# A change to a kernel

A Trainium2 kernel in raw Bass. Each change is traced through the code before it is run; then its result is given, and at the end why.

## The inputs

From the reference program:

~~~python
kernel_name = 'mk_gnn_preln_d2_gnn_r32_6c996a'
~~~

The reference program's inputs, by name, type and shape:

~~~text
x: float32 [50000, 160]
src: int32 [25000]
dst: int32 [25000]
edge_attr_16: float32 [25000, 16]
edge_attr_3: float32 [25000, 3]
edge_attr_4: float32 [25000, 4]
edge_attr_64: float32 [25000, 64]
node_vec1: float32 [50000, 1]
L0_gnn_gamma_s: float32 [64]
L0_gnn_beta_s: float32 [64]
L0_gnn_gamma_v: float32 [32]
L0_gnn_Ws_src: float32 [64, 64]
L0_gnn_Wv_src: float32 [32, 32]
L0_gnn_Ws_dst: float32 [64, 64]
L0_gnn_Wv_dst: float32 [32, 32]
L0_gnn_W_rbf: float32 [16, 224]
L0_gnn_W_alpha: float32 [96, 64]
L0_gnn_alpha_dot: float32 [1, 4, 16]
L0_gnn_Ws_val: float32 [96, 64]
L0_gnn_Wv_val: float32 [128, 32]
L0_gnn_Wg: float32 [64, 32]
L0_gnn_w2_ss: float32 [64]
L0_gnn_w2_sv: float32 [64]
L0_gnn_w2_vs: float32 [32]
L0_gnn_w2_vv0: float32 [32]
L0_gnn_w2_vv1: float32 [32]
L0_gnn_Ws_vlin: float32 [96, 64]
L0_gnn_Wv_vlin: float32 [128, 32]
L0_gnn_Wps: float32 [64, 64]
L0_gnn_Wpv: float32 [32, 32]
L1_gnn_ln1_w0: float32 [64]
L1_gnn_ln1_b0: float32 [64]
L1_gnn_ln1_w1: float32 [32]
L1_gnn_ln2_w0: float32 [64]
L1_gnn_ln2_b0: float32 [64]
L1_gnn_ln2_w1: float32 [32]
L1_gnn_msrc_ws: float32 [64, 64]
L1_gnn_msrc_wv: float32 [32, 32]
L1_gnn_mdst_ws: float32 [64, 64]
L1_gnn_mdst_bs: float32 [64]
L1_gnn_mdst_wv: float32 [32, 32]
L1_gnn_rw1: float32 [64, 64]
L1_gnn_rb1: float32 [64]
L1_gnn_rg1: float32 [64]
L1_gnn_rbe1: float32 [64]
L1_gnn_rw2: float32 [64, 64]
L1_gnn_rb2: float32 [64]
L1_gnn_rg2: float32 [64]
L1_gnn_rbe2: float32 [64]
L1_gnn_rw3: float32 [64, 224]
L1_gnn_roff: float32 [224]
L1_gnn_lin_ws: float32 [96, 128]
L1_gnn_lin_bs: float32 [128]
L1_gnn_lin_wv: float32 [128, 32]
L1_gnn_alpha_dot: float32 [8, 8]
L1_gnn_proj_ws: float32 [64, 64]
L1_gnn_proj_bs: float32 [64]
L1_gnn_proj_wv: float32 [32, 32]
L1_gnn_f1_ws: float32 [64, 192]
L1_gnn_f1_bs: float32 [192]
L1_gnn_f1_wv: float32 [32, 64]
L1_gnn_f2_ws: float32 [128, 64]
L1_gnn_f2_bs: float32 [64]
L1_gnn_f2_wv: float32 [64, 32]
~~~

## The kernel

This version passes the check below. Parts that the changes do not touch are left out, as marked.

~~~python
# ... lines 1 to 4 stand in the diff
F32 = mybir.dt.float32
I32 = mybir.dt.int32
U32 = mybir.dt.uint32
ALU = mybir.AluOpType
ACT = mybir.ActivationFunctionType
AX_X = mybir.AxisListType.X
P = 128
C0, C1 = 64, 32
CV = 3 * C1
D = C0 + CV
WN = 2 * C0 + 3 * C1
EG = 4
NG = 8
FG = 4
RING = 2
EPS = 1e-5
# ... lines 21 to 38 left out
    for name, (rows, cols) in table.items():
# ... lines 40 to 44 left out
class Tick:
    def __init__(self, eng, sem, step=0, per_step=0, before=0):
        self.eng, self.sem, self.step, self.per_step, self.before = eng, sem, step, per_step, before
        self.n = 0
    def mark(self, instruction):
        instruction.then_inc(self.sem, 1)
        self.n += 1
        return self.n
    def wait(self, n):
        self.eng.wait_ge(self.sem, self.step * self.per_step + (self.before + n))
    def link(self, instruction):
        self.wait(self.mark(instruction))
    def done(self):
        self.wait(self.n)
    def close(self):
        assert self.n == self.per_step, (self.n, self.per_step)
def spread(ap, shape):
    return ap.to_broadcast(shape)
def straight(pieces):
    for _ in pieces:
        pass
def link(t, instruction):
    n = t.mark(instruction)
    yield
    t.wait(n)
# ... lines 70 to 80 left out
        last = nc.vector.scalar_tensor_tensor(var, tmp[1], 1.0 / n, tmp[2], ALU.mult, ALU.add)
    else:
        yield from link(t, nc.vector.tensor_tensor(tmp[1], tmp[1], n, ALU.mult))
        last = nc.vector.tensor_tensor(var, tmp[1], tmp[2], ALU.add)
    yield from link(t, last)
MOMENTS = 6
def rsqrt(nc, t, y, v, tmp, ready):
    yield from link(t, nc.vector.tensor_scalar(y.bitcast(I32), v.bitcast(I32), -0.5, RSQRT_SEED, ALU.mult, ALU.add))
    for n in range(3):
        yield from link(t, nc.vector.tensor_tensor(tmp, y, y, ALU.mult))
        yield from link(t, nc.vector.scalar_tensor_tensor(tmp, tmp, -0.5, v, ALU.mult, ALU.mult))
        step = nc.vector.scalar_tensor_tensor(y, tmp, 1.5, y, ALU.add, ALU.mult)
        if n < 2:
            yield from link(t, step)
    step.then_inc(ready, 1)
RSQRT = 9
def prepare(nc, io, w, flags, T):
    with ExitStack() as ctx:
        sem = lambda n: ctx.enter_context(nc.semaphore(n))
        loaded, vec, pe_done = sem("prep_loaded"), sem("prep_vec"), sem("prep_pe")
# ... lines 101 to 108 left out
            def _(sp):
                sp.dma_start(w["t_all"], io["w_all"]).then_inc(loaded, 16)
                sp.dma_start(w["t_l0"], io["w_l0"]).then_inc(loaded, 16)
                sp.dma_start(w["t_l1"], io["w_l1"]).then_inc(loaded, 16)
                sp.dma_start(w["t_ff"], io["w_ff"]).then_inc(loaded, 16)
                sp.dma_start(flags["src"][:, 0:T], io["src"]).then_inc(loaded, 16)
                sp.dma_start(flags["dst"][:, 0:T], io["dst"]).then_inc(loaded, 16)
                sp.dma_start(y_in[:], io["attr4"]).then_inc(loaded, 16)
            @block.tensor
            def _(pe):
                pe.wait_ge(loaded, N_IN)
                for n, l in enumerate((a, b)):
                    for k in range(3):
                        last = nc.tensor.matmul(ps[0:1, n, 0:D], l[f"beta{k}"], l[f"in{k}"], start=(k == 0), stop=(k == 2))
                last.then_inc(pe_done, 1)
                nc.tensor.matmul(ps[:, 2, 0:C1], a["svT"], a["wg"], start=True, stop=True).then_inc(pe_done, 1)
                pe.wait_ge(vec, 4)
                nc.tensor.matmul(ps[0:65, 0, 0:256], c["b0"], c["s"], start=True, stop=True).then_inc(pe_done, 1)
# ... lines 127 to 140 left out
                t.mark(v.tensor_copy(a["first"][0:64, C1 + 128:], ps[0:64, 2, 0:C1]))
                t.link(v.tensor_copy(a["second"][96:128, 128:160], ps[96:128, 2, 0:C1]))
# ... lines 143 to 172 left out
                t.mark(v.tensor_scalar(flags["first"][:], dstf[:], dstf[:, 0:1], None, ALU.is_equal))
                t.link(v.tensor_scalar(flags["last"][:], dstf[:], dstf[:, T - 1:T], None, ALU.is_equal))
                t.link(v.tensor_tensor(flags["mid"][:], flags["first"][:], flags["last"][:], ALU.max))
                t.link(v.tensor_scalar(flags["mid"][:], flags["mid"][:], -1.0, 1.0, ALU.mult, ALU.add))
                t.link(v.tensor_tensor(end[:], flags["first"][:], flags["last"][:], ALU.mult))
                t.link(v.tensor_tensor(flags["last"][:], flags["last"][:], end[:], ALU.subtract))
# ... lines 179 to 184 left out
def nodes(nc, io, w, N_STEPS):
    with ExitStack() as ctx:
        sb = lambda n, s: ctx.enter_context(nc.sbuf_tensor(n, s, F32))
        sem = lambda n: ctx.enter_context(nc.semaphore(n))
# ... lines 189 to 193 left out
        stats = sb("n_stats", [P, NG, 6])
        stat2 = sb("n_stat2", [P, 2, NG, 6])
        mean, negm, var = sb("n_mean", [P, NG]), sb("n_negm", [P, NG]), sb("n_var", [P, NG])
        mean2, var2 = sb("n_mean2", [P, NG]), sb("n_var2", [P, NG])
# ... lines 198 to 200 left out
        tmp = sb("n_tmp", [P, 4, 3 * NG])
        x_in = [sem("n_x_in0"), sem("n_x_in1")]
        vec, filled, fill_out = sem("n_vec"), sem("n_filled"), sem("n_fill_out")
        negm_ready, u_ready, gv_ready = sem("n_negm_ready"), sem("n_u_ready"), sem("n_gv_ready")
        r_ready, out_ready = sem("n_r_ready"), sem("n_out_ready")
# ... lines 206 to 212 left out
        with nc.Block() as block:
            @block.sync
            def _(sp):
                def load(step, b):
                    sp.dma_start(x[:, b], xs[step]).then_inc(x_in[b], 16)
                def store(step):
                    sp.wait_ge(out_ready, step + 1)
                    sp.dma_start(x1s[step], x1[:]).then_inc(x1_out, 16)
                    sp.wait_ge(gv_ready, step + 1)
                    sp.dma_start(gs[step], g[:]).then_inc(g_out, 16)
                    sp.dma_start(aggs[step], fill[:]).then_inc(fill_out, 16)
# ... lines 224 to 286 left out
            def _(act):
                with act.Fori(0, PAIRS) as i:
                    for b in range(2):
                        act_step(act, 2 * i + b, b)
                if ODD:
                    act_step(act, N_STEPS - 1, 0)
            @block.vector
            def _(dve):
                for j in range(NG):
                    nc.vector.tensor_copy(fill[:, j], w["l1"]["fill"]).then_inc(filled, 1)
                with dve.Fori(0, PAIRS) as i:
                    for b in range(2):
# ... lines 299 to 412 stand in the diff
    STEPS = T // EG
# ... lines 414 to 416 left out
    K = 2 * EG
    l = w[("l0", "l1")[layer]]
    table = io[("g", "x1")[layer]]
    RADK = (16, 65)[layer]
    mrow = w[f"mrow{layer}"]
    with ExitStack() as ctx:
        name = lambda n: f"e{layer}_{n}"
        sb = lambda n, s, dt=F32: ctx.enter_context(nc.sbuf_tensor(name(n), s, dt))
        pb = lambda n, s: ctx.enter_context(nc.psum_tensor(name(n), s, F32))
        sem = lambda n: ctx.enter_context(nc.semaphore(name(n)))
        rows = sb("rows", [P, K, D])
        index = sb("index", [P, K], I32)
        yg = sb("yg", [P, 3 * EG, 6])
        rad_in = sb("rad_in", [RADK, EG * P])
# ... lines 431 to 447 left out
            stats = sb("stats", [P, K, 6])
            stat2 = sb("stat2", [P, 2, K, 6])
            mean, negm, var = sb("mean", [P, K]), sb("negm", [P, K]), sb("var", [P, K])
            mean2, var2 = sb("mean2", [P, 2, K]), sb("var2", [P, 2, K])
            share = sb("share", [P, 2 * K])
# ... lines 453 to 455 left out
            r_ready = sem("r_ready")
# ... lines 457 to 461 left out
        vec, zeroed, gate_pe = sem("vec"), sem("zeroed"), sem("gate_pe")
# ... lines 463 to 493 left out
                def load(g):
                    if layer == 0:
                        sp.dma_start(rad_in[:], io["attr16"][:, bass.ds(g * (EG * P), EG * P)]).then_inc(rad_ready, 16)
                    else:
                        sp.dma_start(rad_in[0:64], io["rad"][:, bass.ds(g * (EG * P), EG * P)]).then_inc(rad_ready, 16)
# ... lines 499 to 549 left out
                        last = nc.tensor.transpose(tp[0:m, slot, c * P:(c + 1) * P], src[:, cuts[c]:cuts[c + 1]], w["ident"])
# ... lines 551 to 563 left out
                        nc.tensor.matmul(o[:, 0:D], flags["ones"][0:1, :], mrow, start=False, stop=True)
                        last = nc.tensor.matmul(o[:, D:D + WN], rad_in[:, j * P:(j + 1) * P], l["rad"], start=True, stop=True)
# ... lines 566 to 568 left out
                        nc.tensor.matmul(o[:, 0:B0], T0, l["first"], start=True, stop=True)
                        nc.tensor.matmul(o[:, S0:B0 + CV], T1, l["second"], start=False, stop=True, skip_group_check=True)
                        if layer == 1:
                            nc.tensor.matmul(o[:, S0:B0], flags["ones"][0:1, :], l["sbias"], start=False, stop=True,
                                             skip_group_check=True)
# ... lines 574 to 597 left out
                def move(g, j, kind, n, slot):
                    cols = (2 if kind == "C" else 3) * P
                    act.wait_ge(tp_ready[kind], EG * g + j + 1 + EG)
                    act.wait_ge(mm_ready[kind], EG * g + j + 1)
                    nc.scalar.copy(turned[:, KINDS.index(kind), j % RING, 0:cols], tp[:, slot, 0:cols]).then_inc(tp_moved, 1)
# ... lines 603 to 688 left out
                    def __init__(self, t, acc, o, cols, at, outs):
                        self.t, self.acc, self.o, self.cols, self.y, self.outs = t, acc, o, cols, yg[:, at], outs
# ... lines 691 to 888 left out
        sb = lambda n, s, dt=F32: ctx.enter_context(nc.sbuf_tensor(name(n), s, dt))
        sem = lambda n: ctx.enter_context(nc.semaphore(name(n)))
# ... lines 891 to 893 left out
        wide = sb("wide", [P, 2 * H, P])
# ... lines 895 to 897 left out
        part = sb("part", [P, 2, 2, H])
# ... lines 899 to 902 left out
        vec, wide_ready, turned_ready = sem("vec"), sem("wide_ready"), sem("turned_ready")
# ... lines 904 to 907 left out
            def _(pe):
                for n in range(3):
                    pe.wait_ge(wide_ready, n + 1)
                    src, out = (keys, keys_t) if n == 0 else (wide, turned)
                    for k in range(2 if n == 0 else 2 * H):
                        last = nc.tensor.transpose(out[:, k], src[:, k], w["ident"])
                    last.then_inc(turned_ready, 1)
            @block.scalar
            def _(act):
                act.wait_ge(shifted, 1)
                nc.scalar.activation(logits[:].rearrange("p t h -> p (t h)"), fwd[:].rearrange("p t h -> p (t h)"),
                                     ACT.Exp).then_inc(exp_ready, 1)
# ... lines 920 to 986 left out
def scatter(nc, io, w, flags, T, layer, vals, alpha):
    H = (4, 8)[layer]
    STEPS = T // EG
    l = w[("l0", "l1")[layer]]
    table = io[("x1", "agg")[layer]]
    with ExitStack() as ctx:
        name = lambda n: f"a{layer}_{n}"
        sb = lambda n, s, dt=F32: ctx.enter_context(nc.sbuf_tensor(name(n), s, dt))
        pb = lambda n, s: ctx.enter_context(nc.psum_tensor(name(n), s, F32))
        sem = lambda n: ctx.enter_context(nc.semaphore(name(n)))
        weighted = sb("weighted", [P, EG, D])
        sums = sb("sums", [P, EG, D])
# ... lines 999 to 1002 left out
        rows = sb("rows", [P, EG, D])
        tp, out = pb("tp", [P, RING, 512]), pb("out", [P, RING, 512])
        vec, zeroed, sum_ready, tp_ready = sem("vec"), sem("zeroed"), sem("sum_ready"), sem("tp_ready")
        tp_moved, out_ready, row_ready = sem("tp_moved"), sem("out_ready"), sem("row_ready")
        index_ready, pool_gate = sem("index_ready"), sem("pool_gate")
# ... lines 1008 to 1014 stand in the diff
                    pool.wait_ge(s, value)
                    pool.sem_inc(pool_gate, 1)
                bound = pool.to_reg(io["rows"] - 1)
                with pool.Fori(0, STEPS) as g:
                    for j in range(EG):
                        hold(written[j], 16 * g)
                        nc.gpsimd.tensor_copy(index[:, j:j + 1], flags["row"][:, bass.ds(g * EG + j, 1)]).then_inc(index_ready, 1)
# ... lines 1022 to 1035 left out
            def _(pe):
                pe.sem_inc(tp_ready, EG)
                def turn(i, j, src):
                    pe.wait_ge(tp_moved, i + 1)
                    for c, (a, b) in enumerate(((0, 128), (128, 160))):
                        last = nc.tensor.transpose(tp[0:b - a, j % RING, c * P:(c + 1) * P], src[:, a:b], w["ident"])
                    last.then_inc(tp_ready, 1)
# ... lines 1043 to 1045 left out
                def project(i, j):
                    pe.wait_ge(tp_moved, i + 1 + RING)
                    pe.wait_ge(row_ready, i + 1)
                    nc.tensor.matmul(out[:, j % RING, 0:D], turned[:, j % RING, 0:P], l["p0"], start=True, stop=False)
                    nc.tensor.matmul(out[:, j % RING, 0:D], turned[0:32, j % RING, P:2 * P], l["p1"],
# ... lines 1051 to 1060 stand in the diff
                project(tiles - 1, EG - 1)
                pe.wait_ge(row_ready, tiles - 1 + RING)
                nc.tensor.matmul(out[:, 0, 256:256 + D], flags["tt"][:], sums[:, EG - 1], start=True, stop=True).then_inc(tails_ready, 1)
# ... lines 1064 to 1067 left out
            def _(act):
                act.sem_inc(tp_moved, RING)
                act.sem_inc(row_ready, RING)
                def move(i, j):
                    act.wait_ge(tp_ready, i + 1 + EG)
                    nc.scalar.copy(turned[:, j % RING], tp[:, j % RING, 0:2 * P]).then_inc(tp_moved, 1)
                def keep(i, j, uses):
                    act.wait_ge(out_ready, i + 1)
                    act.wait_ge(written[j], 16 * uses)
# ... lines 1077 to 1086 stand in the diff
                    keep(tiles - EG + j, j, STEPS - 1)
                move(tiles, 0)
                keep(tiles, 0, STEPS)
            @block.vector
            def _(dve):
                v = nc.vector
                for q in range(RING):
# ... lines 1094 to 1100 stand in the diff
                    t.mark(v.tensor_copy(same[:], flags["same"][:, step]))
                    t.mark(v.tensor_tensor(weighted[:].rearrange("p j (h c) -> p j h c", h=H),
                                           vals[:, step, :].rearrange("p j (h c) -> p j h c", h=H),
                                           alpha[:, step, :].unsqueeze(3).to_broadcast([P, EG, H, D // H]), ALU.mult))
                    t.done()
                    t.close()
                    for j in range(EG):
                        if j:
                            dve.wait_ge(sum_ready, EG * g + j)
# ... lines 1110 to 1115 stand in the diff
    N2 = 2 * FG
    c = w["ff"]
    FN = FG * P
    with ExitStack() as ctx:
        sb = lambda n, s, dt=F32: ctx.enter_context(nc.sbuf_tensor("f_" + n, s, dt))
        pb = lambda n, s: ctx.enter_context(nc.psum_tensor("f_" + n, s, F32))
        sem = lambda n: ctx.enter_context(nc.semaphore("f_" + n))
# ... lines 1123 to 1126 left out
        stats, stat2 = sb("stats", [P, N2, 6]), sb("stat2", [P, 2, N2, 6])
        mean, negm, var = sb("mean", [P, N2]), sb("negm", [P, N2]), sb("var", [P, N2])
        share = sb("share", [P, 2 * N2])
        mean2, var2 = sb("mean2", [P, 2, N2]), sb("var2", [P, 2, N2])
        r, r2, tmp = sb("r", [P, N2]), sb("r2", [P, 2, N2]), sb("tmp", [P, 4, 2 * N2])
# ... lines 1132 to 1138 left out
        x_in, o_out = [sem("x_in0"), sem("x_in1")], [sem("o_out0"), sem("o_out1")]
        vec, negm_ready, u_ready, r_ready, y_ready = sem("vec"), sem("negm_ready"), sem("u_ready"), sem("r_ready"), sem("y_ready")
        scale_ready, ns_ready, nv_ready, res_ready = sem("scale_ready"), sem("ns_ready"), sem("nv_ready"), sem("res_ready")
        s_turned, v_turned, s_moved, v_moved = sem("s_turned"), sem("v_turned"), sem("s_moved"), sem("v_moved")
        g_mm, hid_mm, fv_mm, hid_ready, gate_ready = sem("g_mm"), sem("hid_mm"), sem("fv_mm"), sem("hid_ready"), sem("gate_ready")
        f_ready, o_mm, o_ready, gate_pe, pool_gate = sem("f_ready"), sem("o_mm"), sem("o_ready"), sem("gate_pe"), sem("pool_gate")
        grp = lambda a: a.rearrange("(g p j) c -> g p j c", p=P, j=N2)
        xs, aggs, outs = grp(io["x1"]), grp(io["agg"]), grp(io["out"])
        a0s = io["a0"].rearrange("(g p j) c -> g p (j c)", p=P, j=N2)
        FRONT = N2 + MOMENTS + 1 + RSQRT + 2 * N2 + (MOMENTS + 1) + 3 + RSQRT + 1
        HALVES = 2 * STEPS
# ... lines 1150 to 1162 stand in the diff
                def load(s, b):
                    sp.dma_start(x[:, b], xs[s]).then_inc(x_in[b], 16)
                    sp.dma_start(agg[:, b], aggs[s]).then_inc(x_in[b], 16)
                    sp.dma_start(a0[:, b], a0s[s]).then_inc(x_in[b], 16)
# ... lines 1167 to 1182 stand in the diff
                    sp.wait_ge(o_out[slot], 16 * STEPS)
            @block.gpsimd
            def _(pool):
# ... lines 1186 to 1192 stand in the diff
                    nc.gpsimd.tensor_copy(a0_kept[:, b], a0[:, b])
                    nc.gpsimd.tensor_tensor(res[:, b], x[:, b], y[:, b], ALU.add).then_inc(res_ready, 1)
                steps(pool, step)
            @block.vector
            def _(dve):
                v = nc.vector
                flat = lambda a: a.rearrange("p a b -> p (a b)")
                def first_moments(t, n, b, nth):
# ... lines 1201 to 1210 stand in the diff
                        dve.wait_ge(u_ready, N2 * n + j + 1)
                        v.scalar_tensor_tensor(y[:, b, j], u[:, j], r[:, j:j + 1], agg[:, b, j],
                                               ALU.mult, ALU.add).then_inc(y_ready, 1)
                def sum_moments(t, n, b):
                    for j in range(N2):
                        dve.wait_ge(y_ready, N2 * n + j + 1)
# ... lines 1217 to 1236 stand in the diff
                    t.mark(v.tensor_copy(norm[:, b, :, C0], a0[:, b]))
                    t.close()
                    v.tensor_tensor(r2[:], r2[:], a0[:, b].unsqueeze(1).to_broadcast([P, 2, N2]), ALU.mult).then_inc(scale_ready, 1)
                def scalars(n, b):
                    dve.wait_ge(scale_ready, n + 1)
                    for j in range(N2):
                        v.tensor_scalar(norm[:, b, j, 0:C0], y[:, b, j, 0:C0], mean2[:, 0, j:j + 1], r2[:, 0, j:j + 1],
                                        ALU.subtract, ALU.mult).then_inc(ns_ready, 1)
                def gated(k, slot):
                    dve.wait_ge(fv_mm, k + 1)
                    dve.wait_ge(gate_ready, k + 1)
                    if not known(k, 0, 1):
                        dve.wait_ge(o_mm, FG * (k - 1))
# ... lines 1250 to 1314 stand in the diff
                    for part, ready, moved, rows, a, done in ((pS, ns_ready, s_moved, 65, 0, s_turned),
                                                              (pV, nv_ready, v_moved, CV, 65, v_turned)):
                        pe.wait_ge(ready, N2 * step + (h + 1) * FG)
                        pe.sem_inc(gate_pe, 1)
                        pe.wait_ge(moved, k)
                        pe.sem_inc(gate_pe, 1)
                        for j in range(FG):
                            last = nc.tensor.transpose(part[:, j * P:(j + 1) * P], norm[:, b, h * FG + j, a:a + rows], w["ident"])
                        last.then_inc(done, 1)
                def hidden(k, slot):
# ... lines 1325 to 1333 left out
                def output(k, slot):
                    pe.wait_ge(hid_ready, k + 1)
                    pe.wait_ge(f_ready, k + 1)
                    pe.wait_ge(o_ready, FG * k)
                    for j in range(FG):
                        at = slice(j * P, (j + 1) * P)
                        out = pO[:, j // 2, (j % 2) * D:(j % 2 + 1) * D]
                        nc.tensor.matmul(out[:, 0:C0], hid[:, slot, at], c["o"], start=True, stop=True)
# ... lines 1342 to 1351 stand in the diff
                    if back:
                        output(2 * s - 1, 1)
                steps(pe, step)
                hidden(HALVES - 1, 1)
# ... lines 1356 to 1358 left out
            def _(act):
                def move(k, slot):
                    act.wait_ge(s_turned, k + 1)
                    nc.scalar.copy(sT[:, slot], pS[:]).then_inc(s_moved, 1)
                    act.wait_ge(v_turned, k + 1)
# ... lines 1364 to 1375 stand in the diff
                    act.wait_ge(negm_ready, n + 1)
                    act.wait_ge(y_ready, N2 * n)
                    for j in range(N2):
                        nc.scalar.activation(u[:, j], x[:, b, j], ACT.Relu, bias=negm[:, j:j + 1]).then_inc(u_ready, 1)
                def vectors(n, b):
                    act.wait_ge(scale_ready, n + 1)
                    if not known(n, 0, 2):
                        act.wait_ge(v_turned, 2 * n - 2)
# ... lines 1384 to 1403 stand in the diff
        w = {}
        for key, table in (("all", W_ALL), ("l0", W0), ("l1", W1), ("ff", W2)):
# ... lines 1406 to 1416 left out
        flags["ones"] = sb("ones", [1, P])
        w["ones"] = flags["ones"]
# ... lines 1419 to 1425 stand in the diff
                logits = own.enter_context(nc.sbuf_tensor(f"logits{layer}", [P, T, H], F32))
                vals = own.enter_context(nc.sbuf_tensor(f"vals{layer}", [P, T, D], F32))
                edges(nc, io, w, flags, T, layer, vals, logits)
# ... lines 1429 to 1431 left out
def place(table, parts):
    at, cols = offsets(table)
    out = np.zeros((P, cols), np.float32)
    for name, pieces in parts.items():
        a, rows, n = at[name]
# ... lines 1437 to 1442 left out
def by_component(m, rows="cd", cols="dc", comps=(0, 1, 2)):
    C, K = m.shape
# ... lines 1445 to 1472 left out
def kernel(**inputs):
# ... lines 1474 to 1476 left out
    N, E = a["x"].shape[0], a["src"].shape[0]
    unit = P * max(NG, 2 * FG)
    N_ROWS = -(-N // unit) * unit
    T = -(-E // (P * EG)) * EG
    E_ROWS = P * T
# ... lines 1482 to 1485 left out
    def padded(m, rows, fill=0):
# ... lines 1487 to 1528 left out
    back = by_component(f2v, "dc", "cd")
# ... lines 1530 to 1543 left out
    io = {}
    for name, m in arrays.items():
        io[name] = nc.dram_tensor(f"in_{name}", m.shape, mybir.dt.from_np(m.dtype), kind="ExternalInput").ap()
    for name in ("x1", "g", "agg"):
        io[name] = nc.dram_tensor(f"table_{name}", (N_ROWS, D), F32).ap()
    io["rad"] = nc.dram_tensor("table_rad", (64, E_ROWS), F32).ap()
# ... lines 1550 to 1553 left out
~~~

## The check

Each version is built for the chip and then run in the instruction-level simulator with its race detector on. The run must end, and the outputs must be finite and agree with the reference within bounds. A version can fail by a data race, a semaphore race, a deadlock, NaN or inf, wrong values, a read of memory that it has not written, or a refusal by the build. The simulator fills memory that was never written with NaN and refuses most reads of bytes that still belong to an earlier tile.

## Change 1, to the kernel above

~~~diff
--- before.py
+++ after.py
@@ -1,4 +1,5 @@
 from contextlib import ExitStack
+from itertools import zip_longest
 import numpy as np
 import concourse.bass as bass
 from concourse import mybir
@@ -299,114 +300,84 @@
                         dve_step(dve, 2 * i + b, b, i)
                 if ODD:
                     dve_step(dve, N_STEPS - 1, 0, PAIRS)
-def radial(nc, io, w, T):
-    R = max(d for d in range(1, 15) if T % d == 0 and T // d > 2)
-    STEPS = T // R
-    l = w["l1"]
-    with ExitStack() as ctx:
+class Radial:
+    LN = EG + MOMENTS + 1 + RSQRT + 1
+    def __init__(self, nc, io, w, ctx, T):
+        self.nc, self.io, self.l, self.ident, self.groups = nc, io, w["l1"], w["ident"], T // EG
         sb = lambda n, s: ctx.enter_context(nc.sbuf_tensor("r_" + n, s, F32))
         pb = lambda n, s: ctx.enter_context(nc.psum_tensor("r_" + n, s, F32))
         sem = lambda n: ctx.enter_context(nc.semaphore("r_" + n))
         both = lambda f, n, *a: [f(f"{n}{i}", *a) for i in range(2)]
-        rad_in = sb("rad_in", [65, R * P])
-        h = [sb("h1", [65, R * P]), sb("h2", [64, R * P])]
-        z = both(sb, "z", [P, R, 64])
-        stats, tmp = sb("stats", [P, R, 6]), sb("tmp", [P, 4, R])
-        mean, var, factor = sb("mean", [P, R]), sb("var", [P, R]), sb("factor", [P, R])
-        hz = both(pb, "hz", [P, 1024])
-        zt = pb("zt", [64, 2048])
-        loaded, stored, vec, ones_ready, gate_pe = sem("loaded"), sem("stored"), sem("vec"), sem("ones_ready"), sem("gate_pe")
-        h_ready, r_ready, z_ready, zt_ready, ht_ready = (both(sem, n) for n in ("h_ready", "r_ready", "z_ready", "zt_ready", "ht_ready"))
-        part = lambda m, g: m[:, bass.ds(g * (R * P), R * P)]
-        LN = R + MOMENTS + 1 + RSQRT + 1
-        with nc.Block() as block:
-            @block.sync
-            def _(sp):
-                def load(g):
-                    sp.dma_start(rad_in[0:64], part(io["attr64"], g)).then_inc(loaded, 16)
-                def store(g):
-                    sp.wait_ge(ht_ready[1], g + 1)
-                    sp.dma_start(part(io["rad"], g), h[1][:]).then_inc(stored, 16)
-                load(0)
-                with sp.Fori(0, STEPS - 1) as i:
-                    sp.wait_ge(h_ready[0], i + 1)
-                    load(i + 1)
-                    store(i)
-                store(STEPS - 1)
-                sp.wait_ge(stored, 16 * STEPS)
-            @block.tensor
-            def _(pe):
-                def hidden(g, n):
-                    pe.wait_ge(z_ready[n], g)
-                    if n == 0:
-                        pe.wait_ge(loaded, 16 * g + 16)
-                    else:
-                        pe.wait_ge(ht_ready[0], g + 1)
-                    inp, wt = ((rad_in, l["r1"]), (h[0], l["r2"]))[n]
-                    for j in range(R):
-                        last = nc.tensor.matmul(hz[n][:, j * 64:(j + 1) * 64], inp[:, j * P:(j + 1) * P], wt, start=True, stop=True)
-                    last.then_inc(h_ready[n], 1)
-                def turn(g, n, used):
-                    pe.wait_ge(z_ready[n], g + 1)
-                    pe.sem_inc(gate_pe, 1)
-                    pe.wait_ge(ht_ready[1 - n], used)
-                    pe.sem_inc(gate_pe, 1)
-                    for j in range(R):
-                        last = nc.tensor.transpose(zt[:, j * P:(j + 1) * P], z[n][:, j], w["ident"])
-                    last.then_inc(zt_ready[n], 1)
-                pe.wait_ge(ones_ready, 1)
-                hidden(0, 0)
-                turn(0, 0, 0)
-                with pe.Fori(0, STEPS - 1) as i:
-                    hidden(i + 1, 0)
-                    hidden(i, 1)
-                    turn(i + 1, 0, i)
-                    turn(i, 1, i + 2)
-                hidden(STEPS - 1, 1)
-                pe.wait_ge(ht_ready[1], STEPS - 1)
-                turn(STEPS - 1, 1, STEPS)
-            @block.scalar
-            def _(act):
-                def gates(g, n):
-                    act.wait_ge(zt_ready[n], g + 1)
-                    if n == 0:
-                        act.wait_ge(h_ready[1], g)
-                    else:
-                        act.wait_ge(stored, 16 * g)
-                    nc.scalar.activation(h[n][0:64], zt[:, 0:R * P], ACT.Silu, bias=l[f"rbe{n + 1}"],
-                                         scale=l[f"rg{n + 1}"]).then_inc(ht_ready[n], 1)
-                gates(0, 0)
-                with act.Fori(0, STEPS - 1) as i:
-                    gates(i + 1, 0)
-                    gates(i, 1)
-                gates(STEPS - 1, 1)
-            @block.vector
-            def _(dve):
-                v = nc.vector
-                def layer_norm(t, g, n):
-                    rows = hz[n][:, 0:R * 64].rearrange("p (j c) -> p j c", c=64)
-                    wide = lambda a: a[:].unsqueeze(2).to_broadcast([P, R, 64])
-                    dve.wait_ge(h_ready[n], g + 1)
-                    for j in range(R):
-                        k = t.mark(v.bn_stats(stats[:, j], hz[n][:, j * 64:(j + 1) * 64]))
-                    t.wait(k)
-                    straight(moments(nc, t, stats[:], 64, mean[:], var[:], [tmp[:, i] for i in range(4)]))
-                    dve.wait_ge(zt_ready[n], g)
-                    c = t.mark(v.tensor_scalar(var[:], var[:], EPS, None, ALU.add))
-                    t.mark(v.tensor_tensor(z[n][:], rows, wide(mean), ALU.subtract))
-                    t.wait(c)
-                    straight(rsqrt(nc, t, factor[:], var[:], tmp[:, 0], r_ready[n]))
-                    dve.wait_ge(r_ready[n], g + 1)
-                    v.tensor_tensor(z[n][:], z[n][:], wide(factor), ALU.mult).then_inc(z_ready[n], 1)
-                v.memset(h[0][64:65], 1.0)
-                v.memset(rad_in[64:65], 1.0).then_inc(ones_ready, 1)
-                layer_norm(Tick(dve, vec), 0, 0)
-                with dve.Fori(0, STEPS - 1) as i:
-                    t = Tick(dve, vec, i, 2 * LN, LN)
-                    layer_norm(t, i + 1, 0)
-                    layer_norm(t, i, 1)
-                    t.close()
-                layer_norm(Tick(dve, vec, 0, 0, (2 * STEPS - 1) * LN), STEPS - 1, 1)
+        self.rad_in = sb("rad_in", [65, EG * P])
+        self.h = [sb("h1", [65, EG * P]), sb("h2", [64, EG * P])]
+        self.z, self.stats, self.tmp = both(sb, "z", [P, EG, 64]), both(sb, "stats", [P, EG, 6]), both(sb, "tmp", [P, 4, EG])
+        self.mean, self.var, self.factor = (both(sb, n, [P, EG]) for n in ("mean", "var", "factor"))
+        self.hz, self.zt = both(pb, "hz", [P, 512]), pb("zt", [64, EG * P])
+        self.loaded, self.stored, self.ones_ready, self.gate_pe = (sem(n) for n in ("loaded", "stored", "ones_ready", "gate_pe"))
+        self.vec, self.h_ready, self.r_ready, self.z_ready, self.zt_ready, self.ht_ready = (
+            both(sem, n) for n in ("vec", "h_ready", "r_ready", "z_ready", "zt_ready", "ht_ready"))
+    def copies(self, sp):
+        part = lambda m, g: m[:, bass.ds(g * (EG * P), EG * P)]
+        def load(g):
+            sp.dma_start(self.rad_in[0:64], part(self.io["attr64"], g)).then_inc(self.loaded, 16)
+        def store(g):
+            sp.wait_ge(self.ht_ready[1], g + 1)
+            sp.dma_start(part(self.io["rad"], g), self.h[1][:]).then_inc(self.stored, 16)
+        load(0)
+        with sp.Fori(0, self.groups - 1) as i:
+            sp.wait_ge(self.h_ready[0], i + 1)
+            load(i + 1)
+            store(i)
+        store(self.groups - 1)
+        sp.wait_ge(self.stored, 16 * self.groups)
+    def hidden(self, pe, g, n):
+        pe.wait_ge(self.z_ready[n], g)
+        if n == 0:
+            pe.wait_ge(self.loaded, 16 * g + 16)
+        else:
+            pe.wait_ge(self.ht_ready[0], g + 1)
+        inp, wt = ((self.rad_in, self.l["r1"]), (self.h[0], self.l["r2"]))[n]
+        for j in range(EG):
+            last = self.nc.tensor.matmul(self.hz[n][:, j * 64:(j + 1) * 64], inp[:, j * P:(j + 1) * P], wt, start=True, stop=True)
+        last.then_inc(self.h_ready[n], 1)
+    def turn(self, pe, g, n, used):
+        pe.wait_ge(self.z_ready[n], g + 1)
+        pe.sem_inc(self.gate_pe, 1)
+        pe.wait_ge(self.ht_ready[1 - n], used)
+        pe.sem_inc(self.gate_pe, 1)
+        for j in range(EG):
+            last = self.nc.tensor.transpose(self.zt[:, j * P:(j + 1) * P], self.z[n][:, j], self.ident)
+        last.then_inc(self.zt_ready[n], 1)
+    def gates(self, act, g, n):
+        act.wait_ge(self.zt_ready[n], g + 1)
+        if n == 0:
+            act.wait_ge(self.h_ready[1], g)
+        else:
+            act.wait_ge(self.stored, 16 * g)
+        self.nc.scalar.activation(self.h[n][0:64], self.zt[:], ACT.Silu, bias=self.l[f"rbe{n + 1}"],
+                                  scale=self.l[f"rg{n + 1}"]).then_inc(self.ht_ready[n], 1)
+    def ones(self):
+        self.nc.vector.memset(self.h[0][64:65], 1.0)
+        self.nc.vector.memset(self.rad_in[64:65], 1.0).then_inc(self.ones_ready, 1)
+    def layer_norm(self, dve, g, n):
+        v, z, mean, var, factor, tmp = self.nc.vector, self.z[n], self.mean[n], self.var[n], self.factor[n], self.tmp[n]
+        t = Tick(dve, self.vec[n], g, self.LN)
+        wide = lambda a: a[:].unsqueeze(2).to_broadcast([P, EG, 64])
+        dve.wait_ge(self.h_ready[n], g + 1)
+        for j in range(EG):
+            k = t.mark(v.bn_stats(self.stats[n][:, j], self.hz[n][:, j * 64:(j + 1) * 64]))
+        yield
+        t.wait(k)
+        yield from moments(self.nc, t, self.stats[n][:], 64, mean[:], var[:], [tmp[:, i] for i in range(4)])
+        c = t.mark(v.tensor_scalar(var[:], var[:], EPS, None, ALU.add))
+        dve.wait_ge(self.zt_ready[n], g)
+        t.mark(v.tensor_tensor(z[:], self.hz[n][:, 0:EG * 64].rearrange("p (j c) -> p j c", c=64), wide(mean), ALU.subtract))
+        t.wait(c)
+        yield from rsqrt(self.nc, t, factor[:], var[:], tmp[:, 0], self.r_ready[n])
+        t.close()
+        yield
+        dve.wait_ge(self.r_ready[n], g + 1)
+        v.tensor_tensor(z[:], z[:], wide(factor), ALU.mult).then_inc(self.z_ready[n], 1)
 def edges(nc, io, w, flags, T, layer, vals, logits):
     H = (4, 8)[layer]
     SW, VW = C0 // H, C1 // H
@@ -1008,7 +979,12 @@
         written = [sem(f"written{j}") for j in range(EG)]
         tails_ready, merged_ready, tails_written = sem("tails_ready"), sem("merged_ready"), sem("tails_written")
         tiles = EG * STEPS
+        net = Radial(nc, io, w, ctx, T) if layer == 0 else None
         with nc.Block() as block:
+            if net:
+                @block.sync
+                def _(sp):
+                    net.copies(sp)
             @block.gpsimd
             def _(pool):
                 def hold(s, value):
@@ -1051,10 +1027,25 @@
                                      start=False, stop=True).then_inc(out_ready, 1)
                 pe.wait_ge(zeroed, 3)
                 turn_sums(0, 0)
+                if net:
+                    pe.wait_ge(net.ones_ready, 1)
+                    net.hidden(pe, 0, 0)
+                    net.turn(pe, 0, 0, 0)
                 with pe.Fori(0, STEPS - 1) as g:
+                    if net:
+                        net.hidden(pe, g + 1, 0)
+                        net.hidden(pe, g, 1)
                     for j in range(EG):
                         turn_sums(g + (j + 1) // EG, (j + 1) % EG)
                         project(EG * g + j, j)
+                        if net and j == 2:
+                            net.turn(pe, g + 1, 0, g)
+                    if net:
+                        net.turn(pe, g, 1, g + 2)
+                if net:
+                    net.hidden(pe, STEPS - 1, 1)
+                    pe.wait_ge(net.ht_ready[1], STEPS - 1)
+                    net.turn(pe, STEPS - 1, 1, STEPS)
                 for j in range(EG - 1):
                     turn_sums(STEPS - 1, j + 1)
                     project(tiles - EG + j, j)
@@ -1077,10 +1068,17 @@
                     nc.scalar.copy(rows[:, j], out[:, j % RING, 0:D]).then_inc(row_ready, 1)
                 act.wait_ge(zeroed, 3)
                 move(0, 0)
+                if net:
+                    net.gates(act, 0, 0)
                 with act.Fori(0, STEPS - 1) as g:
                     for j in range(EG):
                         move(EG * g + j + 1, j + 1)
                         keep(EG * g + j, j, g)
+                    if net:
+                        net.gates(act, g + 1, 0)
+                        net.gates(act, g, 1)
+                if net:
+                    net.gates(act, STEPS - 1, 1)
                 for j in range(EG):
                     if j < EG - 1:
                         move(tiles - EG + j + 1, j + 1)
@@ -1094,7 +1092,7 @@
                     v.memset(tp[:, q], 0.0).then_inc(zeroed, 1)
                 v.memset(sums[:], 0.0).then_inc(zeroed, 1)
                 dve.wait_ge(zeroed, 3)
-                with dve.Fori(0, STEPS) as g:
+                def add_up(g, others):
                     t = Tick(dve, vec, g, 2)
                     dve.wait_ge(sum_ready, EG * g)
                     step = bass.ds(g * EG, EG)
@@ -1110,6 +1108,17 @@
                         dve.wait_ge(tp_ready, EG * g + j + 1)
                         v.scalar_tensor_tensor(sums[:, j], sums[:, (j - 1) % EG], same[:, j:j + 1], weighted[:, j],
                                                ALU.mult, ALU.add).then_inc(sum_ready, 1)
+                        next(others, None)
+                    straight(others)
+                def together(*pieces):
+                    for _ in zip_longest(*pieces):
+                        yield
+                if net:
+                    net.ones()
+                    straight(net.layer_norm(dve, 0, 0))
+                with dve.Fori(0, STEPS - 1) as g:
+                    add_up(g, together(net.layer_norm(dve, g + 1, 0), net.layer_norm(dve, g, 1)) if net else iter(()))
+                add_up(STEPS - 1, net.layer_norm(dve, STEPS - 1, 1) if net else iter(()))
                 dve.wait_ge(tails_ready, 1)
                 v.tensor_copy(merged[:], out[:, 0, 256:256 + D]).then_inc(merged_ready, 1)
 def feed(nc, io, w, STEPS):
@@ -1150,13 +1159,17 @@
         def known(n, low, high=STEPS):
             return isinstance(n, int) and low <= n < high
         assert STEPS % 2 and STEPS > 4
-        def steps(run, step):
-            step(0, 0, True, False)
-            with run.Fori(0, (STEPS - 2) // 2) as i:
-                step(2 * i + 1, 1, True, True)
-                step(2 * i + 2, 0, True, True)
-            step(STEPS - 2, 1, True, True)
-            step(STEPS - 1, 0, False, True)
+        def steps(run, step, peeled=0):
+            step(0, 0, True, False, False)
+            step(1, 1, True, True, False)
+            pairs = (STEPS - 3) // 2
+            if pairs > peeled:
+                with run.Fori(0, pairs - peeled) as i:
+                    step(2 * i + 2, 0, True, True, True)
+                    step(2 * i + 3, 1, True, True, True)
+            for s in range(2 * (pairs - peeled) + 2, STEPS - 1):
+                step(s, s % 2, True, True, True)
+            step(STEPS - 1, 0, False, True, True)
         with nc.Block() as block:
             @block.sync
             def _(sp):
@@ -1167,16 +1180,18 @@
                 def store(k, step, h, slot):
                     sp.wait_ge(o_ready, FG * (k + 1))
                     sp.dma_start(outs[step][:, h * FG:(h + 1) * FG], o[:, slot]).then_inc(o_out[slot], 16)
-                def step(s, b, front, back):
+                def step(s, b, front, back, more):
                     if not known(s, STEPS - 2):
                         sp.wait_ge(res_ready, s + 1)
                         load(s + 2, b)
+                    if more:
+                        store(2 * s - 3, s - 2, 1, 1)
                     if back:
                         store(2 * s - 2, s - 1, 0, 0)
-                        store(2 * s - 1, s - 1, 1, 1)
                 load(0, 0)
                 load(1, 1)
-                steps(sp, step)
+                steps(sp, step, 1)
+                store(HALVES - 3, STEPS - 2, 1, 1)
                 store(HALVES - 2, STEPS - 1, 0, 0)
                 store(HALVES - 1, STEPS - 1, 1, 1)
                 for slot in range(2):
@@ -1186,7 +1201,7 @@
                 def hold(s, value):
                     pool.wait_ge(s, value)
                     pool.sem_inc(pool_gate, 1)
-                def step(s, b, front, back):
+                def step(s, b, front, back, more):
                     hold(ns_ready, N2 * (s + 1))
                     if back:
                         hold(o_ready, FG * (2 * s - 2))
@@ -1201,10 +1216,12 @@
                     dve.wait_ge(x_in[b], 48 * nth + 48)
                     for j in range(N2):
                         k = t.mark(v.bn_stats(stats[:, j], x[:, b, j]))
+                    yield
                     t.wait(k)
-                    straight(moments(nc, t, stats[:], D, mean[:], var[:], [tmp[:, i, 0:N2] for i in range(4)]))
+                    yield from moments(nc, t, stats[:], D, mean[:], var[:], [tmp[:, i, 0:N2] for i in range(4)])
                     v.tensor_scalar(negm[:], mean[:], -1.0, None, ALU.mult).then_inc(negm_ready, 1)
-                    t.link(v.tensor_scalar(var[:], var[:], EPS, None, ALU.add))
+                    yield from link(t, v.tensor_scalar(var[:], var[:], EPS, None, ALU.add))
+                    yield from rsqrt(nc, t, r[:], var[:], tmp[:, 0, 0:N2], r_ready)
                 def sums(n, b):
                     dve.wait_ge(r_ready, 2 * n + 1)
                     for j in range(N2):
@@ -1217,20 +1234,15 @@
                         t.mark(v.bn_stats(stat2[:, 0, j], y[:, b, j, 0:C0]))
                         k = t.mark(v.bn_stats(stat2[:, 1, j], y[:, b, j, C0:D]))
                     t.wait(k)
-                def factors(t, n, b, between):
-                    def more():
-                        if todo:
-                            between(todo.pop(0))
-                    todo = list(range(FG)) if between else []
-                    for _ in moments(nc, t, stat2[:].rearrange("p i j c -> p (i j) c"), share[:], flat(mean2[:]), flat(var2[:]),
-                                     [tmp[:, k] for k in range(4)]):
-                        more()
-                    t.link(v.tensor_tensor(tmp[:, 3, 0:N2], mean2[:, 1], mean2[:, 1], ALU.mult))
-                    t.link(v.tensor_tensor(var2[:, 1], var2[:, 1], tmp[:, 3, 0:N2], ALU.add))
-                    t.link(v.tensor_scalar(var2[:], var2[:], EPS, None, ALU.add))
+                def factors(t, n, b):
+                    yield from moments(nc, t, stat2[:].rearrange("p i j c -> p (i j) c"), share[:], flat(mean2[:]), flat(var2[:]),
+                                       [tmp[:, k] for k in range(4)])
+                    yield from link(t, v.tensor_tensor(tmp[:, 3, 0:N2], mean2[:, 1], mean2[:, 1], ALU.mult))
+                    yield from link(t, v.tensor_tensor(var2[:, 1], var2[:, 1], tmp[:, 3, 0:N2], ALU.add))
+                    yield from link(t, v.tensor_scalar(var2[:], var2[:], EPS, None, ALU.add))
                     dve.wait_ge(nv_ready, N2 * n)
-                    for _ in rsqrt(nc, t, flat(r2[:]), flat(var2[:]), tmp[:, 0], r_ready):
-                        more()
+                    yield from rsqrt(nc, t, flat(r2[:]), flat(var2[:]), tmp[:, 0], r_ready)
+                    yield
                     dve.wait_ge(r_ready, 2 * n + 2)
                     if not known(n, 0, 2):
                         dve.wait_ge(s_turned, 2 * n - 2)
@@ -1250,65 +1262,59 @@
                     v.scalar_tensor_tensor(f0[:, slot], gate[:, slot], 1.0, p0[:], ALU.add, ALU.mult)
                     v.scalar_tensor_tensor(f1[0:64, slot], gate[0:64, slot], 1.0, p1[:], ALU.add, ALU.mult).then_inc(f_ready, 1)
                 def outputs(k, step, b, h, uses):
-                    def out(j):
-                        if j == 0:
-                            dve.wait_ge(res_ready, step + 1)
-                            dve.wait_ge(o_out[h], 16 * uses)
+                    dve.wait_ge(res_ready, step + 1)
+                    dve.wait_ge(o_out[h], 16 * uses)
+                    for j in range(FG):
                         dve.wait_ge(o_mm, FG * k + (j // 2) * 2 + 2)
                         i = h * FG + j
                         v.scalar_tensor_tensor(o[:, h, j], pO[:, j // 2, (j % 2) * D:(j % 2 + 1) * D], a0_kept[:, b, i:i + 1],
                                                res[:, b, i], ALU.mult, ALU.add).then_inc(o_ready, 1)
-                    return out
-                def step(s, b, front, back):
+                        yield
+                def step(s, b, front, back, more):
                     t = Tick(dve, vec, s + 1, FRONT)
+                    n, o = s + 1, 1 - b
+                    earlier = outputs(2 * s - 3, s - 2, b, 1, s - 2) if more else iter(())
+                    later = outputs(2 * s - 2, s - 1, o, 0, s - 1) if back else iter(())
                     if front:
-                        first_moments(t, s + 1, 1 - b, (s + 1) // 2 if known(s, 0) else nth[b])
-                        straight(rsqrt(nc, t, r[:], var[:], tmp[:, 0, 0:N2], r_ready))
-                    if back:
-                        dve.wait_ge(res_ready, s)
+                        among(first_moments(t, n, o, (s + 1) // 2 if known(s, 0) else nth[b]), earlier)
+                    straight(earlier)
                     if front:
-                        sums(s + 1, 1 - b)
+                        if back:
+                            dve.wait_ge(res_ready, s)
+                        sums(n, o)
                     if back:
                         gated(2 * s - 1, 1)
                     if front:
-                        sum_moments(t, s + 1, 1 - b)
-                    if back:
-                        first = outputs(2 * s - 2, s - 1, 1 - b, 0, s - 1)
-                    if front:
-                        factors(t, s + 1, 1 - b, first if back else None)
-                    elif back:
-                        for j in range(FG):
-                            first(j)
+                        sum_moments(t, n, o)
+                        among(factors(t, n, o), later)
+                    straight(later)
                     gated(2 * s, 0)
                     if front:
-                        scalars(s + 1, 1 - b)
-                    if back:
-                        second = outputs(2 * s - 1, s - 1, 1 - b, 1, s - 1)
-                        for j in range(FG):
-                            second(j)
+                        scalars(n, o)
+                def among(pieces, others):
+                    for _ in pieces:
+                        next(others, None)
                 v.memset(f1[64:65], 1.0)
                 v.memset(share[:, 0:N2], 1.0 / C0)
                 v.memset(share[:, N2:], 1.0 / CV)
                 t = Tick(dve, vec, 0, FRONT)
-                first_moments(t, 0, 0, 0)
-                straight(rsqrt(nc, t, r[:], var[:], tmp[:, 0, 0:N2], r_ready))
+                straight(first_moments(t, 0, 0, 0))
                 sums(0, 0)
                 sum_moments(t, 0, 0)
-                factors(t, 0, 0, None)
+                straight(factors(t, 0, 0))
                 scalars(0, 0)
                 nth = {}
-                step(0, 0, True, False)
-                with dve.Fori(0, (STEPS - 2) // 2) as i:
-                    nth[1], nth[0] = i + 1, i + 1
-                    step(2 * i + 1, 1, True, True)
-                    step(2 * i + 2, 0, True, True)
-                step(STEPS - 2, 1, True, True)
-                step(STEPS - 1, 0, False, True)
+                step(0, 0, True, False, False)
+                step(1, 1, True, True, False)
+                with dve.Fori(0, (STEPS - 3) // 2) as i:
+                    nth[0], nth[1] = i + 1, i + 2
+                    step(2 * i + 2, 0, True, True, True)
+                    step(2 * i + 3, 1, True, True, True)
+                step(STEPS - 1, 0, False, True, True)
+                straight(outputs(HALVES - 3, STEPS - 2, 1, 1, STEPS - 2))
                 gated(HALVES - 1, 1)
                 for h in range(2):
-                    out = outputs(HALVES - 2 + h, STEPS - 1, 0, h, STEPS - 1)
-                    for j in range(FG):
-                        out(j)
+                    straight(outputs(HALVES - 2 + h, STEPS - 1, 0, h, STEPS - 1))
             @block.tensor
             def _(pe):
                 def turn(k, step, b, h):
@@ -1342,10 +1348,11 @@
                         nc.tensor.matmul(out[:, C0:D], f0[:, slot, at], c["ov0"], start=False, stop=True, skip_group_check=True)
                         nc.tensor.matmul(out, f1[:, slot, at], c["ov1"], start=False, stop=True,
                                          skip_group_check=True).then_inc(o_mm, 1)
-                def step(s, b, front, back):
+                def step(s, b, front, back, more):
+                    if back:
+                        hidden(2 * s - 1, 1)
                     turn(2 * s, s, b, 0)
                     if back:
-                        hidden(2 * s - 1, 1)
                         output(2 * s - 2, 0)
                     turn(2 * s + 1, s, b, 1)
                     hidden(2 * s, 0)
@@ -1364,12 +1371,13 @@
                     if not known(k, 0, 2):
                         act.wait_ge(fv_mm, k - 1)
                     nc.scalar.copy(vT[:, slot], pV[:]).then_inc(v_moved, 1)
-                def gates(k, slot):
+                def gate_of(k, slot):
                     act.wait_ge(g_mm, k + 1)
                     if not known(k, 0, 2):
                         act.wait_ge(f_ready, k - 1)
                         act.wait_ge(o_mm, FG * (k - 1))
                     nc.scalar.activation(gate[:, slot], pG[:], ACT.Tanh, scale=0.5).then_inc(gate_ready, 1)
+                def hidden_of(k, slot):
                     act.wait_ge(hid_mm, k + 1)
                     nc.scalar.activation(hid[:, slot], pH[:], ACT.Silu).then_inc(hid_ready, 1)
                 def relu(n, b):
@@ -1384,20 +1392,24 @@
                     for j in range(N2):
                         nc.scalar.activation(norm[:, b, j, C0 + 1:], y[:, b, j, C0:D], ACT.Copy,
                                              scale=r2[:, 1, j:j + 1]).then_inc(nv_ready, 1)
-                def step(s, b, front, back):
-                    move(2 * s, 0)
+                def step(s, b, front, back, more):
+                    if back:
+                        gate_of(2 * s - 1, 1)
                     if front:
                         relu(s + 1, 1 - b)
                     if back:
-                        gates(2 * s - 1, 1)
+                        hidden_of(2 * s - 1, 1)
+                    move(2 * s, 0)
                     move(2 * s + 1, 1)
-                    gates(2 * s, 0)
+                    gate_of(2 * s, 0)
+                    hidden_of(2 * s, 0)
                     if front:
                         vectors(s + 1, 1 - b)
                 relu(0, 0)
                 vectors(0, 0)
                 steps(act, step)
-                gates(HALVES - 1, 1)
+                gate_of(HALVES - 1, 1)
+                hidden_of(HALVES - 1, 1)
 def build(nc, io, N_ROWS, T):
     with ExitStack() as ctx:
         sb = lambda n, s, dt=F32: ctx.enter_context(nc.sbuf_tensor(n, s, dt))
@@ -1419,7 +1431,6 @@
         io["rows"] = N_ROWS
         prepare(nc, io, w, flags, T)
         nodes(nc, io, w, N_ROWS // (P * NG))
-        radial(nc, io, w, T)
         for layer in range(2):
             with ExitStack() as own:
                 H = (4, 8)[layer]
~~~

### Trace

1. Hunks in order.
- Import of `zip_longest`: a Python name used by `together`.
- `radial` removed, class `Radial` added: its tile width goes from R to EG=4. SBUF `r_rad_in`, `r_h1`, `r_h2`, and doubled `z`, `stats`, `tmp`, `mean`, `var`, `factor`; PSUM `hz0`, `hz1` [P,512] and `zt` [64,512]; semaphores `loaded`, `stored`, `ones_ready`, `gate_pe` and six pairs.
- `scatter`: for layer 0, `net` is built inside its ExitStack, a sync block runs `copies`, and PE, ACT and DVE streams get the net's pieces mixed in.
- `scatter` DVE: the Fori over STEPS becomes STEPS-1 trips of `add_up` plus a peeled one, preceded by `net.ones()` and `layer_norm(dve, 0, 0)`.
- `feed`: `steps` is re-split (0, 1, pairs, last), `more` delays output half 1 by one step, moments and factors become generators, and `gates` is split in two on ACT.
- `build`: the call of `radial` is dropped.

2. Does every moved name have a writer? `attr64` is an input, `w["l1"]` is loaded in `prepare`, and `io["rad"]` is read by `edges` only for layer 1 (`if layer == 0: ... else: sp.dma_start(rad_in[0:64], io["rad"]...`). `scatter` of layer 0 is presumably run within the layer loop, on left-out lines; `copies` ends with `sp.wait_ge(self.stored, 16 * self.groups)`. So the write finishes before the block ends.

3. PSUM space in `scatter`. `tp` and `out` are [P, 2, 512] fp32, two 2 KiB banks each. `hz0`, `hz1` and `zt` are one bank each, 64*4 columns used of `hz` and 4*128=512 of `zt`. That is 7 banks of 8. Each matmul output lies in one bank, which the Trainium skill's PSUM page demands. SBUF growth is a few KiB (`rad_in`, two `h`: 2 KiB each; two `z`: 1 KiB each); the total rests also on left-out lines and cannot be formed.

4. Does the Tick count in `layer_norm` close? Marks: 4 `bn_stats`, 6 in moments, the EPS add, the subtract, and in `rsqrt` 1 + 2*3 + 2 = 9. Sum: 4+6+1+1+9 = 21. `LN = EG + MOMENTS + 1 + RSQRT + 1` = 4+6+1+9+1 = 21. `t.close()` holds. Each n has its own `vec[n]`, so the interleaved chains do not fill each other's counts.

5. The start of `scatter`, layer 0, with real semaphore values. DVE queue:
- memsets of `tp` (2) and `sums` (1), `dve.wait_ge(zeroed, 3)`;
- `net.ones()`: `ones_ready` = 1;
- `straight(net.layer_norm(dve, 0, 0))`, whose first instruction is `dve.wait_ge(self.h_ready[n], g + 1)`, that is `h_ready[0] >= 1`;
- only then the Fori, whose `add_up(0, ...)` writes `sums[:, 0]` with `.then_inc(sum_ready, 1)`.

PE queue:
- `pe.sem_inc(tp_ready, EG)`, `pe.wait_ge(zeroed, 3)`;
- `turn_sums(0, 0)`;
- `pe.wait_ge(net.ones_ready, 1)`, `net.hidden(pe, 0, 0)`, whose last matmul increments `h_ready[0]`;
- `net.turn(pe, 0, 0, 0)`, then the loop.

Question: does `turn_sums(0, 0)` depend on the first `add_up`?

6. The body of `turn_sums` is in left-out lines 1043 to 1045. What it must do is fixed by printed lines. `turn(i, j, src)` waits only on `tp_moved` and transposes `src`. The loop body calls `turn_sums(g + (j + 1) // EG, (j + 1) % EG)` then `project(EG * g + j, j)`, so the turning runs one tile ahead, and `turn_sums(0, 0)` turns tile 0, the one projected at g=0, j=0. Tile 0 is `sums[:, 0]` after `add_up(0)`. The scalar_tensor_tensor into `sums[:, j]` signals by `sum_ready` alone. `zeroed >= 3` covers only the memset. Without a wait on `sum_ready >= 1` ahead of that transpose, the kernel before the change would turn zeros or race with the DVE write; that kernel passes, and its `turn_sums` is untouched. So the PE must hold at `sum_ready >= 1` inside `turn_sums(0, 0)`.

7. Could the DVE write of tile 0 occur without the net? No: every `sum_ready` increment in printed lines sits in `add_up`, after `layer_norm(dve, 0, 0)` in the same queue. Could `h_ready[0]` be raised elsewhere? Its only increment is in `hidden(…, 0)` on PE, first called after `turn_sums(0, 0)`. Could the PE run ahead? The Trainium skill's TensorE page says matmuls stay in program order and only LDWEIGHTS are pulled ahead; a semaphore wait in the stream therefore blocks `hidden(0, 0)`. The cycle stands:
- PE waits for `sum_ready >= 1`, at 0;
- DVE waits for `h_ready[0] >= 1`, at 0.

ACT waits in `move(0, 0)` for `tp_ready >= 5`, at 4. SP's `load(0)` lands, then it waits for `h_ready[0] >= 1`. The gpsimd queue needs results from later. Nothing breaks the cycle.

8. For completeness, a middle trip of the interleaving, supposing the start had passed. At trip g, PE does `hidden(g+1,0)`, `hidden(g,1)` first; the latter needs `ht_ready[0] >= g+1`, from ACT's `gates(g,0)`, issued at the end of ACT trip g-1 (or before the loop for g=0), after `keep(EG*(g-1)+3, 3, g-1)`, whose `out_ready` PE produced in its own trip g-1. That closes. `gates(g,1)` needs `zt_ready[1] >= g+1`, from `turn(g,1,g+2)` at the end of PE trip g, which waits `ht_ready[0] >= g+2` from ACT's preceding `gates(g+1,0)`; no cycle there.

9. `feed` briefly. With `pairs = (STEPS-3)//2`, steps 2 to STEPS-2 are covered, then STEPS-1. SP peels one pair so `known(s, STEPS - 2)` skips the load at STEPS-2; `load(s+2)` stays within range. Output half 1 of step s-2 is produced in step s by `earlier`; the tail adds `outputs(HALVES - 3, ...)` on DVE and `store(HALVES - 3, ...)` on SP. `among` is defined before the first call of `step`. No build error appears here; the full waits of the left-out parts were not traced, and this runs after layer 0's `scatter`.

10. Weighing. The cycle in step 7 is met on every schedule at the start of `scatter(layer 0)`. It hangs on an unprinted wait, but one that the printed data flow and the passing version force. Nothing refused by the build was seen, and before the hang the new code only runs memsets and one load, with no race. The forecast is a deadlock between PE at `turn_sums(0, 0)` and DVE at the first `layer_norm`.

Verdict before the run: it deadlocks (chance of passing: 5 in 100).

### Result

The version deadlocked.

~~~text
DeadlockException: Deadlock detected!
simulate(): machine quiescent with 18 timeline(s) still parked — deadlock:
  core 0 I-2640: parked on SemWait { wait: SyncWait { sync_type: semaphore, id: 153, ant_name: Some("a0_row_ready"), wait_mode: sem_ge_reg, wait_value: None, wait_reg: Some("Pool_tmp_2631") }, receive_overhead_ns: 8 }
  core 0 I-2677: parked on SemWait { wait: SyncWait { sync_type: semaphore, id: 149, ant_name: Some("a0_sum_ready"), wait_mode: sem_ge_imm, wait_value: Some(1), wait_reg: None }, receive_overhead_ns: 12 }
  core 0 I-2847: parked on SemWait { wait: SyncWait { sync_type: semaphore, id: 150, ant_name: Some("a0_tp_ready"), wait_mode: sem_ge_imm, wait_value: Some(5), wait_reg: None }, receive_overhead_ns: 8 }
  core 0 I-2943: parked on SemWait { wait: SyncWait { sync_type: semaphore, id: 169, ant_name: Some("r_h_ready0"), wait_mode: sem_ge_imm, wait_value: Some(1), wait_reg: None }, receive_overhead_ns: 7 }
[cut]
~~~

## Trying a fix

Step 7 found this: `a0_sum_ready` (1) parks PE and `r_h_ready0` (1) parks DVE; `a0_tp_ready` (5) is ACT following. The message is cut. The repair must queue `net.hidden(pe, 0, 0)` before `turn_sums(0, 0)`; DVE's order can stay.

~~~diff
--- before.py
+++ after.py
@@ -1027,9 +1027,9 @@
                                      start=False, stop=True).then_inc(out_ready, 1)
                 pe.wait_ge(zeroed, 3)
-                turn_sums(0, 0)
                 if net:
                     pe.wait_ge(net.ones_ready, 1)
                     net.hidden(pe, 0, 0)
                     net.turn(pe, 0, 0, 0)
+                turn_sums(0, 0)
                 with pe.Fori(0, STEPS - 1) as g:
                     if net:
~~~

PE now needs only `ones_ready`, `loaded` and `z_ready[0]` before it reaches `turn_sums(0, 0)`. None of these depends on `add_up`, so DVE finishes its first `layer_norm` and then raises `sum_ready`. No count or tile changes. The later trips and the end of the loop close on the printed waits. The main risk is the re-split `feed`, which the hang hid and whose left-out waits cannot be checked; its printed counts agree. Chance of passing: 85 in 100.

The patched version passed the check.

The run confirms the reorder for this check, not on a chip. It cures the fault and does not over-order: DVE ends its first `layer_norm` before any `add_up` anyway. "must queue" is too strong: DVE could instead have put its first write of `sums` ahead of the first `layer_norm`. "needs only" omits `pe.wait_ge(zeroed, 3)`, which DVE's first memsets satisfy. The sentence on the later trips rests also on the left-out body of `turn_sums`, not on printed waits alone. `feed` passed only together with the rest. No other place needed mending for this check.

## Why change 1 failed

The deciding rule comes from the code: each stream waits in order, so an increment queued behind a wait cannot help to release that wait. Before the change `radial` ran in its own block, and the vector loop of `scatter` started right after its memsets and the wait for them. A chip would hang too: the Trainium skill's page on debugging hangs lists an unsatisfiable set of semaphore waits as a usual cause.

The trace in hindsight. The forecast was right. Steps 5 to 7 decided it. The recounts agree: 7 banks, `LN` 21, and `tp_ready` needing 5 from an initial 4.

Step 6 rested on left-out lines, inferring the wait on `sum_ready >= 1`; I-2677 prints that wait and settles it. Step 8's supposed middle trip is borne out by the pass of the patched version. The left-out parts of `feed` in step 9 were untraced; the patched version passed the check with these `feed` changes in place. No second fault showed.

To carry over. When one block's prologue is merged into another's engine streams, compare the order of the two prologues on each pair of engines: a first piece placed before the merged work on one engine but after it on another closes a cycle if, on each of the two, what stands first waits for what stands second on the other.
